# A change to a kernel

A Trainium2 kernel in raw Bass. Each change is traced through the code before it is run; then its result is given, and at the end why.

## The inputs

The reference program's inputs, by name, type and shape:

~~~text
x: float32 [32, 64, 256]
ctx_1024: float32 [32, 1601, 256]
mask_BxSxS2_bk0: bool [32, 64, 1601]
L0_xattn_Wq: float32 [256, 256]
L0_xattn_Wk: float32 [256, 256]
L0_xattn_Wv: float32 [256, 256]
L0_attn_in_proj_w: float32 [1024, 256]
L0_attn_conv_w: float32 [512, 4]
L0_attn_conv_b: float32 [512]
L0_attn_x_proj_w: float32 [33, 512]
L0_attn_A_log: float32 [512, 16]
L0_attn_D_param: float32 [512]
L0_attn_dt_w: float32 [512, 1]
L0_attn_dt_b: float32 [512]
L0_attn_out_w: float32 [256, 512]
L0_attn_ln_g: float32 [512]
L0_attn_ln_b: float32 [512]
L0_ffn_gate_weight: float32 [8, 256]
L0_ffn_shared_gate_up: float32 [1876, 256]
L0_ffn_shared_down: float32 [256, 938]
L0_ffn_experts_gate_up: float32 [8, 1876, 256]
L0_ffn_experts_down: float32 [8, 256, 938]
~~~

## The kernel

This version passes the check below. Parts that the changes do not touch are left out, as marked.

~~~python
from contextlib import ExitStack
import numpy as np
import concourse.bass as bass
from concourse import mybir
F32 = mybir.dt.float32
BF16 = mybir.dt.bfloat16
F16 = mybir.dt.float16
U8 = mybir.dt.uint8
U32 = mybir.dt.uint32
ALU = mybir.AluOpType
ACT = mybir.ActivationFunctionType
AX = mybir.AxisListType
P = 128
BATCH, SEQ, DIM = 32, 64, 256
TOKENS = BATCH * SEQ
TILES = TOKENS // P
HALVES = DIM // P
CTX = 1601
KROWS = CTX // P
KREST = CTX - KROWS * P
KT = KROWS + 1
INNER, STATE, TAPS = 512, 16, 4
Q = INNER // P
CHUNK = 512
CHUNKS = TOKENS // CHUNK
CB = CHUNK // SEQ
PADDED = SEQ + TAPS - 1
EXPERTS, TOPK, FF = 8, 2, 938
FP = 118
FG = 8
SLOTS = 256
SLOT_TILES = TOKENS * TOPK // SLOTS + EXPERTS - 1
# ... lines 33 to 36 left out
        self.sem, self.n = sem, 0
# ... lines 38 to 41 left out
def build(nc, x, ctx_rows, mask_t, wq, wk, wv_t, in_w_t, conv_w, conv_b, bc_w_t, dt_row_t, a_log,
# ... lines 43 to 46 left out
    def sem(name):
        stage_sems.append(nc.alloc_semaphore(name=name))
        return stage_sems[-1]
# ... lines 50 to 53 left out
    def sb(stack, name, shape, dt=F32):
        return stack.enter_context(nc.sbuf_tensor(name, shape, dt))
    with keep:
        xres = sb(keep, "xres", [P, TILES, DIM])
        xnT = sb(keep, "xnT", [P, HALVES, TOKENS])
        ident = sb(keep, "ident", [P, P])
# ... lines 60 to 63 left out
        banks = [keep.enter_context(nc.psum_tensor(f"bank{i}", [P, 512], F32)) for i in range(8)]
        ten_rows = [None]
        xs_rows = nc.dram_tensor("xs_rows", (SLOT_TILES * SLOTS, DIM), F32, kind="Internal").ap()
        ys_rows = nc.dram_tensor("ys_rows", (SLOT_TILES * SLOTS, DIM), F32, kind="Internal").ap()
        def layernorm(tag, stack, before=None):
            xn = sb(stack, f"xn_{tag}", [P, TILES, DIM])
# ... lines 70 to 72 left out
            xn_ready, turned, bank_free = sem(f"xn_ready_{tag}"), sem(f"turned_{tag}"), sem(f"turn_free_{tag}")
            def vector(dve):
                for i in range(TILES):
                    if before:
                        before(dve, i)
                    dve.bn_stats(stats[:, i, :], xres[:, i, :]).then_inc(stats_done, 1)
# ... lines 79 to 82 left out
                dve.reciprocal(rstd[:, :], rstd[:, :]).then_inc(rstd_done, 1)
                dve.wait_ge(rstd_done, 1)
                for i in range(TILES):
                    dve.tensor_scalar(xn[:, i, :], xres[:, i, :], meanvar[:, i, 0:1], rstd[:, i:i + 1],
                                      ALU.subtract, ALU.mult).then_inc(xn_ready, 1)
            def scalar(act):
                act.wait_ge(aggr_done, TILES)
                act.activation(rstd[:, :], meanvar[:, :, 1], ACT.Sqrt, bias=epsc[:, 0:1]).then_inc(std_done, 1)
                for g in range(TILES // 2):
                    act.wait_ge(turned, g + 1)
                    act.copy(xnT[:, :, g * 2 * P:(g + 1) * 2 * P],
                             banks[g % 2][:, :].rearrange("p (h t) -> p h t", h=HALVES)).then_inc(bank_free, 1)
            def tensor(pe):
                for g in range(TILES // 2):
                    pe.wait_ge(xn_ready, 2 * g + 2)
                    if g >= 2:
                        pe.wait_ge(bank_free, g - 1)
                    for h in range(HALVES):
                        for t in range(2):
                            at = (h * 2 + t) * P
                            last = pe.transpose(banks[g % 2][:, at:at + P],
                                                xn[:, 2 * g + t, h * P:(h + 1) * P], ident[:, :])
                    last.then_inc(turned, 1)
# ... lines 106 to 112 stand in the diff
                wk_sb = sb(first, "wk_sb", [P, HALVES, DIM])
                wqk = sb(first, "wqk", [P, HALVES, DIM])
                x_in = [sem(f"x_in{i}") for i in range(4)]
                zero = sb(first, "zero", [P, DIM])
# ... lines 117 to 123 stand in the diff
                with nc.Block() as block:
                    @block.sync
                    def _(sp):
                        for c in range(4):
                            sp.dma_start(xres[:, c * nx:(c + 1) * nx, :],
                                         x[c * nx * P:(c + 1) * nx * P, :].rearrange("(i p) d -> p i d", p=P)
                                         ).then_inc(x_in[c], 16)
                        sp.dma_start(ident[:, :], ident_in).then_inc(ident_in_s, 16)
                        for dst, src in ((wq_sb, wq), (wk_sb, wk), (wv_sb, wv_t)):
                            sp.dma_start(dst[:, :, :], src.rearrange("(h p) d -> p h d", p=P)).then_inc(w_in, 16)
                        sp.wait_ge(zero_set, 1)
                        sp.dma_start(xs_rows.rearrange("(p r) d -> p r d", p=P),
                                     zero[:, :].unsqueeze(1).broadcast_to([P, SLOT_TILES * SLOTS // P, DIM])).then_inc(xs_zeroed, 16)
                        sp.wait_ge(w_in, 48)
                        sp.wait_ge(xs_zeroed, 16)
                    @block.vector
                    def _(dve):
# ... lines 141 to 146 stand in the diff
                        sca(act)
                        for k in range(HALVES):
                            act.wait_ge(wqk_done, k + 1)
                            act.copy(wqk[:, k, :], banks[2 + k][:, 0:DIM]).then_inc(wqk_copied, 1)
# ... lines 151 to 157 stand in the diff
                        pe.wait_ge(w_in, 48)
                        ten(pe)
                        for k in range(HALVES):
                            for h in range(HALVES):
                                mm = pe.matmul(banks[2 + k][:, 0:DIM], wq_sb[:, h, k * P:(k + 1) * P], wk_sb[:, h, :],
                                               start=(h == 0), stop=(h == HALVES - 1))
                            mm.then_inc(wqk_done, 1)
                        pe.wait_ge(wqk_copied, HALVES)
                        pe.wait_ge(ln_copied, TILES // 2)
# ... lines 167 to 386 stand in the diff
            cw = sb(st, "cw", [P, Q, TAPS])
            cb = sb(st, "cb", [P, Q])
            bc_w = sb(st, "bc_w", [P, Q, 2 * STATE])
            dt_row = sb(st, "dt_row", [P, Q, P])
            a_neg = sb(st, "a_neg", [P, Q, STATE])
            dpar = sb(st, "dpar", [P, Q])
            dtw = sb(st, "dtw", [P, Q])
            dtb = sb(st, "dtb", [P, Q])
            out_w = sb(st, "out_w", [P, Q, DIM])
# ... lines 396 to 399 left out
            sel = sb(st, "sel", [6 * STATE, 2 * STATE, P // 2], U32)
# ... lines 401 to 412 left out
            with nc.Block() as block:
                @block.sync
                def _(sp):
                    for dst, src in loads:
                        with nc.allow_non_contiguous_dma("a few small vectors"):
                            sp.dma_start(dst[tuple([slice(None)] * len(dst.shape))], src).then_inc(weights_in, 16)
                    sp.wait_ge(weights_in, 16 * len(loads))
                @block.vector
                def _(dve):
# ... lines 422 to 424 left out
                    for q in range(Q):
                        dve.tensor_scalar(d_diag[:, q, :], ident[:, :], dpar[:, q:q + 1], None, ALU.mult).then_inc(small_set, 1)
                @block.scalar
                def _(act):
                    sca(act)
                    act.wait_ge(weights_in, 16 * len(loads))
                    act.activation(a_neg[:, :, :], a_neg[:, :, :], ACT.Exp).then_inc(a_exp, 1)
                    act.wait_ge(a_exp, 1)
                    act.mul(a_neg[:, :, :], a_neg[:, :, :], -1.0).then_inc(a_done, 1)
# ... lines 434 to 438 left out
            xb = sb(st, "xb", [P, Q, CHUNK])
            sz = sb(st, "sz", [P, Q, CHUNK])
            dt = sb(st, "dt", [P, Q, CHUNK])
            xdt = sb(st, "xdt", [P, Q, CHUNK])
            tmp = sb(st, "tmp", [P, Q, CHUNK])
            tmp2 = sb(st, "tmp2", [P, Q, CHUNK])
            tmp3 = sb(st, "tmp3", [P, Q, CHUNK])
            small = sb(st, "small", [P, Q, CHUNK], U8)
            bc_parts = sb(st, "bc_parts", [6 * STATE, CHUNK], BF16)
            bc_mid = sb(st, "bc_mid", [2 * STATE, CHUNK], BF16)
# ... lines 449 to 478 left out
            with nc.Block() as block:
                @block.tensor
                def _(pe):
# ... lines 482 to 498 left out
                    def chunk(c, first=False):
                        for k in range(2 * Q):
# ... lines 501 to 507 left out
                            for h in range(HALVES):
                                mm = pe.matmul(banks[b][:, :], in_w[:, h, k * P:(k + 1) * P],
                                               xnT[:, h, bass.ds(c * CHUNK, CHUNK)], start=(h == 0), stop=(h == HALVES - 1))
                            mm.then_inc(in_done[b], 1)
                        pe.wait_ge(in_copied[0], 2 * c + 2)
                        pe.wait_ge(in_copied[1], 2 * c + 2)
                        for q in range(Q):
                            pe.wait_ge(xb_ready, Q * c + q + 1)
                            mm = pe.matmul(banks[0][:, :], dt_row[:, q, :], xb[:, q, :], start=(q == 0), stop=(q == Q - 1))
                        mm.then_inc(dt_done, 1)
                        for q in range(Q):
                            mm = pe.matmul(banks[1][0:2 * STATE, :], bc_w[:, q, :], xb[:, q, :], start=(q == 0), stop=(q == Q - 1))
                        mm.then_inc(bc_done, 1)
# ... lines 521 to 538 left out
                        for q in range(Q):
                            pe.wait_ge(y_copied, Q * c + q + 1)
                            mm = pe.matmul(banks[0][:, :], mean_w[:, :], yc[:, q, :], start=(q == 0), stop=(q == Q - 1))
                        mm.then_inc(mean_done, 1)
                        for q in range(Q):
                            pe.wait_ge(sq_ready, Q * c + q + 1)
                            mm = pe.matmul(banks[1][:, :], mean_w[:, :], sq[:, q, :], start=(q == 0), stop=(q == Q - 1))
                        mm.then_inc(var_done, 1)
                        pe.wait_ge(yfin, Q * c + Q)
                        for t in range(CHUNK // P):
                            if t >= 2:
                                pe.wait_ge(op_added, 4 * c + t - 1)
                            for q in range(Q):
                                mm = pe.matmul(banks[2 + t % 2][:, 0:DIM], yc[:, q, t * P:(t + 1) * P], out_w[:, q, :],
                                               start=(q == 0), stop=(q == Q - 1))
                            mm.then_inc(op_done, 1)
# ... lines 555 to 559 left out
                def _(act):
                    def states(c, j, s, first=False):
# ... lines 562 to 566 left out
                        act.copy(b_sb[s][:, :], BB[s][:, :]).then_inc(b_copied[s], 1)
                        for q in range(Q):
                            if q == 0 and not first:
                                act.wait_ge(h_ready[s], Q * k)
                            act.activation(dA[s][:, q, :, 1:SEQ], dt[:, q, :].rearrange("p (b l) -> p b l", l=SEQ)[:, :, 1:SEQ],
                                           ACT.Exp, scale=a_neg[:, q, bass.ds(n, 1)]).then_inc(dA_ready[s], 1)
                    def chunk(c, first=False):
                        for k in range(2 * Q):
                            b, q = k % 4, k % Q
                            act.wait_ge(in_done[b], 2 * c + k // 4 + 1)
                            if k < Q:
                                if k == 0 and not first:
                                    act.wait_ge(conv_done, Q * c)
                                act.copy(xpad[:, q, :, TAPS - 1:PADDED],
                                         banks[b][:, :].rearrange("p (b l) -> p b l", l=SEQ)).then_inc(in_copied[b], 1)
# ... lines 582 to 624 left out
                def _(dve):
# ... lines 626 to 639 left out
                    def chunk(c, first=False):
# ... lines 641 to 653 left out
                        hi, mid, lo = (bc_parts[2 * STATE * k:2 * STATE * (k + 1), :] for k in range(3))
                        base = 5 * c
# ... lines 656 to 667 left out
                        steps = 7 * c
# ... lines 669 to 698 left out
                        for t in range(CHUNK // P):
                            dve.wait_ge(op_done, 4 * c + t + 1)
                            rows = xres[:, bass.ds(4 * c + t, 1), :].rearrange("p o d -> p (o d)")
# ... lines 702 to 725 left out
        with ExitStack() as st:
            X = EXPERTS
# ... lines 728 to 734 left out
            xh = [sb(st, f"xn_{n}", [P, HALVES, TOKENS], F16) for n in ("hi", "lo")]
            raw = [sb(st, f"raw_gu{h}", [P, 2 * FG * FP]) for h in range(HALVES)] + [sb(st, "raw_down", [FP, FG, DIM])]
            gu = [[sb(st, f"gu_{n}{w}", [P, HALVES, 2 * FG * FP], F16) for n in ("hi", "lo")] for w in range(2)]
            down = [[sb(st, f"down_{n}{w}", [FP, FG, DIM], F16) for n in ("hi", "lo")] for w in range(2)]
# ... lines 739 to 759 left out
            before = sb(small_st, "before", [P, X, TILES])
# ... lines 761 to 777 left out
            with nc.Block() as block:
# ... lines 779 to 797 left out
                def _(pe):
# ... lines 799 to 801 left out
                    for t in range(TILES):
                        for h in range(HALVES):
                            mm = pe.matmul(banks[2][:, t * X:(t + 1) * X], xnT[:, h, t * P:(t + 1) * P],
# ... lines 805 to 895 left out
            xsT = [[sb(st, f"xsT_{n}{p}", [P, HALVES, SLOTS], F16) for n in ("hi", "lo")] for p in range(2)]
            sg = [sb(st, f"sg{b}", [FP, 2, SLOTS]) for b in range(2)]
            h32 = [sb(st, f"h32_{b}", [FP, 2, SLOTS]) for b in range(2)]
            hh = [[sb(st, f"h_{n}{p}", [FP, FG, SLOTS], F16) for n in ("hi", "lo")] for p in range(2)]
# ... lines 900 to 915 left out
            GB, UB, DB, TB = banks[0:2], banks[2:4], banks[4:6], banks[6:8]
# ... lines 917 to 982 left out
                    def wait(semaphore, n):
                        if not (isinstance(n, int) and n <= 0):
                            pe.wait_ge(semaphore, n)
                    def turn(c, p):
                        pe.wait_ge(xs_in[p], 16 * c + 16)
                        wait(xs_lo[p], c)
                        for h in range(HALVES):
                            for t in range(2):
                                at = (h * 2 + t) * P
                                mm = pe.transpose(TB[p][:, at:at + P], xs_in_sb[p][:, t, h * P:(h + 1) * P], ident[:, :])
                        mm.then_inc(xs_turned[p], 1)
# ... lines 994 to 1016 left out
                    def project(m, p, u, w):
                        pe.wait_ge(w_lo[2], u + 1)
                        for b in range(2):
                            pe.wait_ge(h_lo[b], 2 * m + 2)
                        for t in range(2):
                            wait(d_taken[t], m)
                            n = 0
                            for g in range(FG):
                                for wp, hp in PASSES:
                                    mm = pe.matmul(DB[t][:, 0:DIM], hh[p][hp][:, g, t * P:(t + 1) * P], down[w][wp][:, g, :],
                                                   start=(n == 0), stop=(n == 3 * FG - 1))
                                    n += 1
                            mm.then_inc(d_done[t], 1)
# ... lines 1030 to 1040 left out
                    def wait(semaphore, n):
                        if not (isinstance(n, int) and n <= 0):
                            act.wait_ge(semaphore, n)
# ... lines 1044 to 1083 left out
                    def wait(semaphore, n):
                        if not (isinstance(n, int) and n <= 0):
                            dve.wait_ge(semaphore, n)
# ... lines 1087 to 1191 left out
~~~

## The check

Each version is built for the chip and then run in the instruction-level simulator with its race detector on. The run must end, and the outputs must be finite and agree with the reference within bounds. A version can fail by a data race, a semaphore race, a deadlock, NaN or inf, wrong values, a read of memory that it has not written, or a refusal by the build. The simulator fills memory that was never written with NaN and refuses most reads of bytes that still belong to an earlier tile.

## Change 1, to the kernel above

~~~diff
--- before.py
+++ after.py
@@ -106,7 +106,7 @@
             return vector, scalar, tensor, bank_free
         att = ExitStack()
         with att:
-            qkT = sb(att, "qkT", [P, HALVES, TOKENS])
+            qk = [sb(att, f"qk_{n}", [P, HALVES, TOKENS], F16) for n in ("hi", "lo")]
             wv_sb = sb(att, "wv_sb", [P, HALVES, DIM])
             with ExitStack() as first:
                 wq_sb = sb(first, "wq_sb", [P, HALVES, DIM])
@@ -117,7 +117,7 @@
                 zero_set, xs_zeroed = sem("zero_set"), sem("xs_zeroed")
                 ident_in_s, w_in, eps_set = sem("ident_loaded"), sem("attention_weights_loaded"), sem("eps_set")
                 wqk_done, wqk_copied = sem("wqk_done"), sem("wqk_copied")
-                qk_done, qk_copied = sem("qk_done"), sem("qk_copied")
+                qk_done, qk_hi, qk_lo = sem("qk_done"), sem("qk_hi"), sem("qk_lo")
                 nx = TILES // 4
                 vec, sca, ten, ln_copied = layernorm(
                     "a", first, lambda dve, i: dve.wait_ge(x_in[i // nx], 16) if i % nx == 0 else None)
@@ -141,6 +141,11 @@
                         dve.memset(epsc[:, :], EPS).then_inc(eps_set, 1)
                         dve.memset(zero[:, :], 0.0).then_inc(zero_set, 1)
                         vec(dve)
+                        for n in range(HALVES * CHUNKS):
+                            h, c = n % HALVES, n // HALVES
+                            dve.wait_ge(qk_hi, n + 1)
+                            dve.tensor_tensor(qk[1][:, h, c * CHUNK:(c + 1) * CHUNK], banks[4 + n % 4][:, :],
+                                              qk[0][:, h, c * CHUNK:(c + 1) * CHUNK], ALU.subtract).then_inc(qk_lo, 1)
                     @block.scalar
                     def _(act):
                         act.wait_ge(eps_set, 1)
@@ -151,7 +156,7 @@
                         for n in range(HALVES * CHUNKS):
                             h, c = n % HALVES, n // HALVES
                             act.wait_ge(qk_done, n + 1)
-                            act.copy(qkT[:, h, c * CHUNK:(c + 1) * CHUNK], banks[4 + n % 4][:, :]).then_inc(qk_copied, 1)
+                            act.copy(qk[0][:, h, c * CHUNK:(c + 1) * CHUNK], banks[4 + n % 4][:, :]).then_inc(qk_hi, 1)
                     @block.tensor
                     def _(pe):
                         pe.wait_ge(ident_in_s, 16)
@@ -167,220 +172,310 @@
                         for n in range(HALVES * CHUNKS):
                             h, c = n % HALVES, n // HALVES
                             if n >= 4:
-                                pe.wait_ge(qk_copied, n - 3)
+                                pe.wait_ge(qk_lo, n - 3)
                             for k in range(HALVES):
                                 mm = pe.matmul(banks[4 + n % 4][:, :], wqk[:, k, h * P:(h + 1) * P],
                                                xnT[:, k, c * CHUNK:(c + 1) * CHUNK],
                                                start=(k == 0), stop=(k == HALVES - 1))
                             mm.then_inc(qk_done, 1)
             with ExitStack() as st:
-                ctx_sb = [sb(st, f"ctx{s}", [P, KT, DIM]) for s in range(2)]
-                ctxT = [sb(st, f"ctxT{s}", [P, KT * HALVES, P]) for s in range(2)]
-                mask_words = [sb(st, f"mask{s}", [P, KT, SEQ // 4], U32) for s in range(2)]
+                RAW, NAT, TWO = 2, 4, 2
+                raw = [sb(st, f"ctx_raw{n}", [P, KT, DIM]) for n in range(RAW)]
+                nat = [[sb(st, f"ctx_{x}{n}", [P, KT, DIM], F16) for x in ("hi", "lo")] for n in range(NAT)]
+                ctxT = [sb(st, f"ctxT{n}", [P, KT * HALVES, 2, P], F16) for n in range(TWO)]
+                mask_words = [sb(st, f"mask{n}", [P, KT, SEQ // 4], U32) for n in range(NAT)]
                 mask_sb = [m[:, :, :].bitcast(U8) for m in mask_words]
-                sc = [sb(st, f"scores{s}", [P, KT, SEQ]) for s in range(2)]
-                rowmax = [sb(st, f"rowmax{s}", [P, KT]) for s in range(2)]
-                rowsum = [sb(st, f"rowsum{s}", [P, KT]) for s in range(2)]
-                rowinv = [sb(st, f"rowinv{s}", [P, KT]) for s in range(2)]
+                sc = [sb(st, f"scores{n}", [P, KT, SEQ]) for n in range(TWO)]
+                pr = [[sb(st, f"probs_{x}{n}", [P, KT, SEQ], F16) for x in ("hi", "lo")] for n in range(TWO)]
+                rowmax = [sb(st, f"rowmax{n}", [P, KT]) for n in range(TWO)]
+                rowsum = [sb(st, f"rowsum{n}", [P, KT]) for n in range(TWO)]
+                rowinv = [sb(st, f"rowinv{n}", [P, KT]) for n in range(TWO)]
                 fill = sb(st, "fill", [P, KT, SEQ])
-                pcT = sb(st, "pcT", [P, HALVES, P])
+                ident16 = sb(st, "ident16", [P, P], F16)
+                pcT = [sb(st, f"pcT{n}", [P, HALVES, P]) for n in range(TWO)]
+                SB, TB, PB, OB = banks[0:2], banks[2:6], banks[6], banks[7]
+                TB16 = [t[:, :].bitcast(F16) for t in TB]
+                ident16_set = sem("ident16_set")
                 own_turn = sem("own_turn")
                 cleared, fill_set = sem("padding_cleared"), sem("fill_set")
-                ctx_in = [sem(f"ctx_in{s}") for s in range(2)]
-                turned = [sem(f"ctx_turned{b}") for b in range(2)]
-                turn_free = [sem(f"turn_bank_free{b}") for b in range(2)]
-                s_done = [sem(f"scores_done{s}") for s in range(2)]
-                s_copied = [sem(f"scores_copied{s}") for s in range(2)]
-                s_masked = [sem(f"scores_masked{s}") for s in range(2)]
-                s_max = [sem(f"scores_max{s}") for s in range(2)]
-                s_shift = [sem(f"scores_shifted{s}") for s in range(2)]
-                s_exp = [sem(f"scores_exp{s}") for s in range(2)]
-                s_sum = [sem(f"scores_sum{s}") for s in range(2)]
-                s_inv = [sem(f"scores_inverse{s}") for s in range(2)]
-                p_ready = [sem(f"probs_ready{s}") for s in range(2)]
+                ctx_in = [sem(f"ctx_in{n}") for n in range(RAW)]
+                nat_hi_b, nat_hi_a = sem("ctx_hi_b"), sem("ctx_hi_a")
+                nat_lo_b, nat_lo_a = sem("ctx_lo_b"), sem("ctx_lo_a")
+                turned = sem("ctx_turned")
+                ev_act, ev_dve = sem("turned_copied_act"), sem("turned_copied_dve")
+                s_done, s_copied, s_masked = sem("scores_done"), sem("scores_copied"), sem("scores_masked")
+                s_max, s_shift, s_exp = sem("scores_max"), sem("scores_shifted"), sem("scores_exp")
+                s_sum, s_inv, p_full = sem("scores_sum"), sem("scores_inverse"), sem("probs_full")
+                p_hi, p_lo = sem("probs_hi"), sem("probs_lo")
                 pv_done, pv_copied = sem("pv_done"), sem("pv_copied")
                 o_done, o_added = sem("attention_out_done"), sem("attention_out_added")
-                GROUPS = [list(range(g, min(g + 4, KT * HALVES))) for g in range(0, KT * HALVES, 4)]
+                BLOCKS = KT * HALVES * 2
+                PER = 8
+                GROUPS = [(g, min(g + PER, BLOCKS)) for g in range(0, BLOCKS, PER)]
                 NG = len(GROUPS)
+                BY_ACT = (2, 5)
+                BY_DVE = tuple(g for g in range(NG) if g not in BY_ACT)
                 PARTS = [(0, 7), (7, KT)]
-                PAIRS = BATCH // 2
+                A, B = (0, 6), (6, KT)
+                P_SCALE = 4096.0
+                def wait(engine, semaphore, n):
+                    if not (isinstance(n, int) and n <= 0):
+                        engine.wait_ge(semaphore, n)
+                def steps(engine, step):
+                    head, tail = 2, BATCH - 2
+                    for k in range(-2, head):
+                        step(0, 0, k)
+                    with engine.Fori(0, (tail - head) // NAT) as j:
+                        for c in range(NAT):
+                            step(NAT * j, NAT // 2 * j, head + c)
+                    for k in range(tail, BATCH + 1):
+                        step(0, 0, k)
+                def exists(base, c):
+                    return not isinstance(base, int) or 0 <= c < BATCH
+                def copied(engine, base, c, g):
+                    while g < 0:
+                        g, c = g + NG, c - 1
+                    by, s_ = (BY_ACT, ev_act) if g in BY_ACT else (BY_DVE, ev_dve)
+                    wait(engine, s_, base * len(by) + c * len(by) + by.index(g) + 1 if exists(base, c) else 0)
                 with nc.Block() as block:
                     @block.sync
                     def _(sp):
-                        sp.wait_ge(cleared, 4)
-                        def load(i, s):
-                            base = (2 * i + s) * CTX
-                            rows, rest = bass.ds(base, KROWS * P), bass.ds(base + KROWS * P, KREST)
-                            sp.dma_start(ctx_sb[s][:, 0:KROWS, :],
-                                         ctx_rows[rows, :].rearrange("(p t) d -> p t d", t=KROWS)).then_inc(ctx_in[s], 16)
-                            sp.dma_start(mask_words[s][:, 0:KROWS, :],
-                                         mask_t[rows, :].rearrange("(p t) q -> p t q", t=KROWS)).then_inc(ctx_in[s], 16)
-                            sp.dma_start(ctx_sb[s][0:KREST, KROWS, :], ctx_rows[rest, :]).then_inc(ctx_in[s], 16)
-                            sp.dma_start(mask_words[s][0:KREST, KROWS, :], mask_t[rest, :]).then_inc(ctx_in[s], 16)
-                        load(0, 0)
-                        load(0, 1)
-                        with sp.Fori(1, PAIRS) as i:
-                            for s in range(2):
-                                sp.wait_ge(pv_done, 2 * i + s - 1)
-                                sp.wait_ge(s_masked[s], 2 * i)
-                                load(i, s)
+                        def load(base, c):
+                            n, m = c % RAW, c % NAT
+                            first = (base + c) * CTX
+                            rows, rest = bass.ds(first, KROWS * P), bass.ds(first + KROWS * P, KREST)
+                            wait(sp, nat_lo_a, base + c - 1)
+                            wait(sp, nat_lo_b, base + c - 1)
+                            wait(sp, s_masked, 2 * base + 2 * c - 6)
+                            sp.dma_start(raw[n][:, 0:KROWS, :],
+                                         ctx_rows[rows, :].rearrange("(p t) d -> p t d", t=KROWS)).then_inc(ctx_in[n], 16)
+                            sp.dma_start(mask_words[m][:, 0:KROWS, :],
+                                         mask_t[rows, :].rearrange("(p t) q -> p t q", t=KROWS)).then_inc(ctx_in[n], 16)
+                            sp.dma_start(raw[n][0:KREST, KROWS, :], ctx_rows[rest, :]).then_inc(ctx_in[n], 16)
+                            sp.dma_start(mask_words[m][0:KREST, KROWS, :], mask_t[rest, :]).then_inc(ctx_in[n], 16)
+                        sp.wait_ge(cleared, RAW + NAT)
+                        for b in range(NAT):
+                            load(0, b)
+                        with sp.Fori(0, BATCH // NAT - 1) as j:
+                            for c in range(NAT):
+                                load(NAT * j, NAT + c)
                     @block.vector
                     def _(dve):
-                        for s in range(2):
-                            dve.memset(ctx_sb[s][:, KROWS, :], 0.0).then_inc(cleared, 1)
-                            dve.memset(mask_words[s][:, KROWS, :], 0).then_inc(cleared, 1)
+                        for n in range(RAW):
+                            dve.memset(raw[n][:, KROWS, :], 0.0).then_inc(cleared, 1)
+                        for n in range(NAT):
+                            dve.memset(mask_words[n][:, KROWS, :], 0).then_inc(cleared, 1)
                         dve.memset(fill[:, :, :], 1e-9).then_inc(fill_set, 1)
+                        dve.tensor_copy(ident16[:, :], ident[:, :]).then_inc(ident16_set, 1)
                         dve.wait_ge(fill_set, 1)
-                        def softmax(i, s):
-                            for n, (a, b) in enumerate(PARTS):
-                                k = 2 * i + n + 1
-                                view = sc[s][:, a:b, :]
-                                if n == 0:
-                                    dve.wait_ge(ctx_in[s], 64 * i + 64)
-                                dve.wait_ge(s_copied[s], k)
-                                dve.sem_inc(own_turn, 1)
-                                dve.copy_predicated(view, mask_sb[s][:, a:b, :], fill[:, a:b, :]).then_inc(s_masked[s], 1)
-                                dve.wait_ge(s_masked[s], k)
-                                dve.tensor_reduce(rowmax[s][:, a:b], view, AX.X, ALU.max).then_inc(s_max[s], 1)
-                            for n, (a, b) in enumerate(PARTS):
-                                k = 2 * i + n + 1
-                                view = sc[s][:, a:b, :]
-                                dve.wait_ge(s_exp[s], k)
-                                dve.tensor_reduce(rowsum[s][:, a:b], view, AX.X, ALU.add).then_inc(s_sum[s], 1)
-                                dve.wait_ge(s_sum[s], k)
-                                dve.reciprocal(rowinv[s][:, a:b], rowsum[s][:, a:b]).then_inc(s_inv[s], 1)
-                                dve.wait_ge(s_inv[s], k)
-                                dve.tensor_tensor(view, view, rowinv[s][:, a:b].unsqueeze(2).broadcast_to([P, b - a, SEQ]),
-                                                  ALU.mult).then_inc(p_ready[s], 1)
-                        def add_out(i):
-                            dve.wait_ge(o_done, i + 1)
-                            dve.tensor_tensor(xres[:, bass.ds(i, 1), :].rearrange("p o d -> p (o d)"),
-                                              xres[:, bass.ds(i, 1), :].rearrange("p o d -> p (o d)"),
-                                              banks[7][:, 0:DIM], ALU.add).then_inc(o_added, 1)
-                        softmax(0, 0)
-                        with dve.Fori(0, PAIRS - 1) as i:
-                            softmax(i, 1)
-                            softmax(i + 1, 0)
-                            add_out(i)
-                        softmax(PAIRS - 1, 1)
-                        add_out(PAIRS - 1)
+                        def mask_max(base, c, n):
+                            a, b = PARTS[n]
+                            k = 2 * base + 2 * c + n + 1
+                            view = sc[c % TWO][:, a:b, :]
+                            dve.wait_ge(s_copied, k)
+                            dve.sem_inc(own_turn, 1)
+                            dve.copy_predicated(view, mask_sb[c % NAT][:, a:b, :], fill[:, a:b, :]).then_inc(s_masked, 1)
+                            dve.wait_ge(s_masked, k)
+                            dve.tensor_reduce(rowmax[c % TWO][:, a:b], view, AX.X, ALU.max).then_inc(s_max, 1)
+                        def sums(base, c, n):
+                            a, b = PARTS[n]
+                            k = 2 * base + 2 * c + n + 1
+                            dve.wait_ge(s_exp, k)
+                            dve.tensor_reduce(rowsum[c % TWO][:, a:b], sc[c % TWO][:, a:b, :], AX.X, ALU.add).then_inc(s_sum, 1)
+                            dve.wait_ge(s_sum, k)
+                            dve.reciprocal(rowinv[c % TWO][:, a:b], rowsum[c % TWO][:, a:b]).then_inc(s_inv, 1)
+                        def low(base, c, n):
+                            a, b = PARTS[n]
+                            dve.wait_ge(p_hi, 2 * base + 2 * c + n + 1)
+                            dve.scalar_tensor_tensor(pr[c % TWO][1][:, a:b, :], sc[c % TWO][:, a:b, :], P_SCALE,
+                                                     pr[c % TWO][0][:, a:b, :], ALU.mult, ALU.subtract).then_inc(p_lo, 1)
+                        def turned_out(base, c, groups):
+                            for g in groups:
+                                a, b = GROUPS[g]
+                                if g == 0:
+                                    wait(dve, s_done, 2 * base + 2 * c - 2)
+                                dve.wait_ge(turned, NG * base + NG * c + g + 1)
+                                dve.tensor_copy(ctxT[c % TWO][:, a // 2:b // 2, :, :],
+                                                TB16[(NG * c + g) % 4][:, 0:(b - a) * P]
+                                                .rearrange("p (b x k) -> p b x k", x=2, k=P)).then_inc(ev_dve, 1)
+                        def step(base, half, c):
+                            if exists(base, c):
+                                dve.wait_ge(ctx_in[c % RAW], 64 * half + 64 * (c // 2) + 64)
+                                mask_max(base, c, 0)
+                                mask_max(base, c, 1)
+                            if exists(base, c + 1):
+                                turned_out(base, c + 1, (0, 1))
+                            if exists(base, c):
+                                sums(base, c, 0)
+                            if exists(base, c + 1):
+                                turned_out(base, c + 1, (3,))
+                            if exists(base, c):
+                                sums(base, c, 1)
+                            if exists(base, c + 1):
+                                turned_out(base, c + 1, (4,))
+                            if exists(base, c + 2):
+                                d = c + 2
+                                a, b = B
+                                dve.wait_ge(nat_hi_b, base + d + 1)
+                                dve.tensor_tensor(nat[d % NAT][1][:, a:b, :], raw[d % RAW][:, a:b, :], nat[d % NAT][0][:, a:b, :],
+                                                  ALU.subtract).then_inc(nat_lo_b, 1)
+                            if exists(base, c + 1):
+                                turned_out(base, c + 1, (6,))
+                            if exists(base, c):
+                                low(base, c, 0)
+                                low(base, c, 1)
+                            if c % 2 == 0 and exists(base, c - 2):
+                                i = half + c // 2 - 1
+                                dve.wait_ge(o_done, i + 1)
+                                rows = xres[:, bass.ds(i, 1), :].rearrange("p o d -> p (o d)")
+                                dve.tensor_tensor(rows, rows, OB[:, 0:DIM], ALU.add).then_inc(o_added, 1)
+                        steps(dve, step)
+                        i = BATCH // 2 - 1
+                        dve.wait_ge(o_done, i + 1)
+                        dve.tensor_tensor(xres[:, i, :], xres[:, i, :], OB[:, 0:DIM], ALU.add).then_inc(o_added, 1)
                     @block.gpsimd
                     def _(pool):
-                        def shift(i, s):
-                            for n, (a, b) in enumerate(PARTS):
-                                k = 2 * i + n + 1
-                                view = sc[s][:, a:b, :]
-                                pool.wait_ge(s_max[s], k)
-                                pool.tensor_tensor(view, view, rowmax[s][:, a:b].unsqueeze(2).broadcast_to([P, b - a, SEQ]),
-                                                   ALU.subtract).then_inc(s_shift[s], 1)
-                        with pool.Fori(0, PAIRS) as i:
-                            shift(i, 0)
-                            shift(i, 1)
+                        def shift(base, c, n):
+                            a, b = PARTS[n]
+                            view = sc[c % TWO][:, a:b, :]
+                            pool.wait_ge(s_max, 2 * base + 2 * c + n + 1)
+                            pool.tensor_tensor(view, view, rowmax[c % TWO][:, a:b].unsqueeze(2).broadcast_to([P, b - a, SEQ]),
+                                               ALU.subtract).then_inc(s_shift, 1)
+                        def normalize(base, c, n):
+                            a, b = PARTS[n]
+                            view = sc[c % TWO][:, a:b, :]
+                            pool.wait_ge(s_inv, 2 * base + 2 * c + n + 1)
+                            pool.tensor_tensor(view, view, rowinv[c % TWO][:, a:b].unsqueeze(2).broadcast_to([P, b - a, SEQ]),
+                                               ALU.mult).then_inc(p_full, 1)
+                        def step(base, half, c):
+                            if exists(base, c):
+                                shift(base, c, 0)
+                                shift(base, c, 1)
+                                normalize(base, c, 0)
+                                normalize(base, c, 1)
+                            if exists(base, c + 2):
+                                d = c + 2
+                                a, b = A
+                                pool.wait_ge(nat_hi_a, base + d + 1)
+                                pool.tensor_tensor(nat[d % NAT][1][:, a:b, :], raw[d % RAW][:, a:b, :], nat[d % NAT][0][:, a:b, :],
+                                                   ALU.subtract).then_inc(nat_lo_a, 1)
+                        steps(pool, step)
                     @block.scalar
                     def _(act):
-                        def turn_out(i, s):
-                            for g, blocks in enumerate(GROUPS):
-                                n = s * NG + g
-                                act.wait_ge(turned[n % 2], NG * i + n // 2 + 1)
-                                act.copy(ctxT[s][:, blocks[0]:blocks[-1] + 1, :],
-                                         banks[n % 2][:, 0:len(blocks) * P].rearrange("p (b k) -> p b k", k=P)
-                                         ).then_inc(turn_free[n % 2], 1)
-                        def copy_scores(i, s, first=False):
-                            for n, (a, b) in enumerate(PARTS):
-                                k = 2 * i + n + 1
-                                act.wait_ge(s_done[s], k)
-                                if n == 0 and not first:
-                                    act.wait_ge(pv_done, 2 * i + s - 1)
-                                act.mul(sc[s][:, a:b, :], banks[2 + 2 * s + n][:, 0:(b - a) * SEQ]
-                                        .rearrange("p (t q) -> p t q", q=SEQ), DIM ** -0.5).then_inc(s_copied[s], 1)
-                        def exps(i, s):
-                            for n, (a, b) in enumerate(PARTS):
-                                k = 2 * i + n + 1
-                                view = sc[s][:, a:b, :]
-                                act.wait_ge(s_shift[s], k)
-                                act.activation(view, view, ACT.Exp).then_inc(s_exp[s], 1)
-                        def pv_out(i, s, first=False):
-                            act.wait_ge(pv_done, 2 * i + s + 1)
-                            if s == 0 and not first:
-                                act.wait_ge(o_done, i)
-                            act.copy(pcT[:, :, s * SEQ:(s + 1) * SEQ],
-                                     banks[6][:, 0:HALVES * SEQ].rearrange("p (h q) -> p h q", q=SEQ)
-                                     ).then_inc(pv_copied, 1)
-                        def pair(i, first=False, last=False):
-                            exps(i, 0)
-                            turn_out(i, 1)
-                            copy_scores(i, 1, first)
-                            pv_out(i, 0, first)
-                            exps(i, 1)
-                            if not last:
-                                turn_out(i + 1, 0)
-                                copy_scores(i + 1, 0)
-                            pv_out(i, 1)
-                        turn_out(0, 0)
-                        copy_scores(0, 0, first=True)
-                        pair(0, first=True)
-                        with act.Fori(1, PAIRS - 1) as i:
-                            pair(i)
-                        pair(PAIRS - 1, last=True)
+                        def copy_scores(base, c, n):
+                            a, b = PARTS[n]
+                            act.wait_ge(s_done, 2 * base + 2 * c + n + 1)
+                            wait(act, p_lo, 2 * base + 2 * c - 2)
+                            act.mul(sc[c % TWO][:, a:b, :], SB[n][:, 0:(b - a) * SEQ]
+                                    .rearrange("p (t q) -> p t q", q=SEQ), DIM ** -0.5).then_inc(s_copied, 1)
+                        def exps(base, c, n):
+                            a, b = PARTS[n]
+                            view = sc[c % TWO][:, a:b, :]
+                            act.wait_ge(s_shift, 2 * base + 2 * c + n + 1)
+                            act.activation(view, view, ACT.Exp).then_inc(s_exp, 1)
+                        def high(base, c, n):
+                            a, b = PARTS[n]
+                            act.wait_ge(p_full, 2 * base + 2 * c + n + 1)
+                            wait(act, pv_done, base + c - 1)
+                            act.mul(pr[c % TWO][0][:, a:b, :], sc[c % TWO][:, a:b, :], P_SCALE).then_inc(p_hi, 1)
+                        def rows_hi(base, half, c, tiles, done):
+                            a, b = tiles
+                            act.wait_ge(ctx_in[c % RAW], 64 * half + 64 * (c // 2) + 64)
+                            wait(act, pv_done, base + c - 3)
+                            act.copy(nat[c % NAT][0][:, a:b, :], raw[c % RAW][:, a:b, :]).then_inc(done, 1)
+                        def turned_out(base, c, g):
+                            a, b = GROUPS[g]
+                            act.wait_ge(turned, NG * base + NG * c + g + 1)
+                            act.copy(ctxT[c % TWO][:, a // 2:b // 2, :, :], TB16[(NG * c + g) % 4][:, 0:(b - a) * P]
+                                     .rearrange("p (b x k) -> p b x k", x=2, k=P)).then_inc(ev_act, 1)
+                        def step(base, half, c):
+                            if exists(base, c):
+                                copy_scores(base, c, 0)
+                                copy_scores(base, c, 1)
+                            if exists(base, c + 2):
+                                rows_hi(base, half, c + 2, B, nat_hi_b)
+                            if exists(base, c):
+                                exps(base, c, 0)
+                            if exists(base, c + 1):
+                                turned_out(base, c + 1, 2)
+                            if exists(base, c):
+                                exps(base, c, 1)
+                            if exists(base, c + 1):
+                                turned_out(base, c + 1, 5)
+                            if exists(base, c + 2):
+                                rows_hi(base, half, c + 2, A, nat_hi_a)
+                            if exists(base, c):
+                                high(base, c, 0)
+                                high(base, c, 1)
+                            if exists(base, c - 1):
+                                d = c - 1
+                                pair = half + d // 2
+                                act.wait_ge(pv_done, base + d + 1)
+                                if d % 2 == 0:
+                                    wait(act, o_done, pair - 1)
+                                act.mul(pcT[d // 2 % TWO][:, :, d % 2 * SEQ:(d % 2 + 1) * SEQ],
+                                        PB[:, 0:HALVES * SEQ].rearrange("p (h q) -> p h q", q=SEQ),
+                                        1.0 / P_SCALE).then_inc(pv_copied, 1)
+                        steps(act, step)
                     @block.tensor
                     def _(pe):
-                        def turn(i, s, first=False):
-                            pe.wait_ge(ctx_in[s], 64 * i + 64)
-                            for g, blocks in enumerate(GROUPS):
-                                n = s * NG + g
-                                if not (first and n < 2):
-                                    pe.wait_ge(turn_free[n % 2], NG * i + n // 2)
-                                for at, blk in enumerate(blocks):
-                                    t, h = blk // HALVES, blk % HALVES
-                                    mm = pe.transpose(banks[n % 2][:, at * P:(at + 1) * P],
-                                                      ctx_sb[s][:, t, h * P:(h + 1) * P], ident[:, :])
-                                mm.then_inc(turned[n % 2], 1)
-                        def scores(i, s, first=False):
-                            for n in (s * NG + NG - 1, s * NG + NG - 2):
-                                pe.wait_ge(turn_free[n % 2], NG * i + n // 2 + 1)
-                            if not first:
-                                pe.wait_ge(s_copied[s], 2 * i)
+                        PASSES = ((0, 0), (0, 1), (1, 0))
+                        def scores(base, c):
+                            copied(pe, base, c, NG - 1)
+                            copied(pe, base, c, BY_ACT[-1])
+                            wait(pe, s_copied, 2 * base + 2 * c)
                             for n, (a, b) in enumerate(PARTS):
                                 for t in range(a, b):
+                                    i = 0
                                     for h in range(HALVES):
-                                        mm = pe.matmul(banks[2 + 2 * s + n][:, (t - a) * SEQ:(t - a + 1) * SEQ],
-                                                       ctxT[s][:, t * HALVES + h, :],
-                                                       qkT[:, h, bass.ds((2 * i + s) * SEQ, SEQ)],
-                                                       start=(h == 0), stop=(h == HALVES - 1))
-                                mm.then_inc(s_done[s], 1)
-                        def weigh(i, s, first=False):
-                            pe.wait_ge(p_ready[s], 2 * i + 2)
-                            if not (first and s == 0):
-                                pe.wait_ge(pv_copied, 2 * i + s)
+                                        for cp, qp in PASSES:
+                                            mm = pe.matmul(SB[n][:, (t - a) * SEQ:(t - a + 1) * SEQ],
+                                                           ctxT[c % TWO][:, t * HALVES + h, cp, :],
+                                                           qk[qp][:, h, bass.ds((base + c) * SEQ, SEQ)],
+                                                           start=(i == 0), stop=(i == 3 * HALVES - 1))
+                                            i += 1
+                                mm.then_inc(s_done, 1)
+                        def turn(base, c):
+                            pe.wait_ge(nat_lo_a, base + c + 1)
+                            for g, (a, b) in enumerate(GROUPS):
+                                if a // 4 >= B[0] or b // 4 >= B[0]:
+                                    pe.wait_ge(nat_lo_b, base + c + 1)
+                                copied(pe, base, c, g - 4)
+                                for i in range(a, b):
+                                    t, h, x = i // 4, i // 2 % 2, i % 2
+                                    mm = pe.transpose(TB16[(NG * c + g) % 4][:, (i - a) * P:(i - a + 1) * P],
+                                                      nat[c % NAT][x][:, t, h * P:(h + 1) * P], ident16[:, :])
+                                mm.then_inc(turned, 1)
+                        def weigh(base, c):
+                            pe.wait_ge(p_lo, 2 * base + 2 * c + 2)
+                            wait(pe, pv_copied, base + c)
                             for h in range(HALVES):
+                                i = 0
                                 for t in range(KT):
-                                    mm = pe.matmul(banks[6][:, h * SEQ:(h + 1) * SEQ], ctx_sb[s][:, t, h * P:(h + 1) * P],
-                                                   sc[s][:, t, :], start=(t == 0), stop=(t == KT - 1))
+                                    for cp, pp in PASSES:
+                                        mm = pe.matmul(PB[:, h * SEQ:(h + 1) * SEQ], nat[c % NAT][cp][:, t, h * P:(h + 1) * P],
+                                                       pr[c % TWO][pp][:, t, :], start=(i == 0), stop=(i == 3 * KT - 1))
+                                        i += 1
                             mm.then_inc(pv_done, 1)
-                        def project(i, first=False):
+                        def project(i, n):
                             pe.wait_ge(pv_copied, 2 * i + 2)
-                            if not first:
-                                pe.wait_ge(o_added, i)
+                            wait(pe, o_added, i)
                             for h in range(HALVES):
-                                mm = pe.matmul(banks[7][:, 0:DIM], pcT[:, h, :], wv_sb[:, h, :],
+                                mm = pe.matmul(OB[:, 0:DIM], pcT[n][:, h, :], wv_sb[:, h, :],
                                                start=(h == 0), stop=(h == HALVES - 1))
                             mm.then_inc(o_done, 1)
-                        def pair(i, first=False, last=False):
-                            turn(i, 1, first)
-                            scores(i, 1, first)
-                            weigh(i, 0, first)
-                            if not last:
-                                turn(i + 1, 0)
-                                scores(i + 1, 0)
-                            weigh(i, 1)
-                            project(i, first)
-                        pe.wait_ge(fill_set, 1)
-                        turn(0, 0, first=True)
-                        scores(0, 0, first=True)
-                        pair(0, first=True)
-                        with pe.Fori(1, PAIRS - 1) as i:
-                            pair(i)
-                        pair(PAIRS - 1, last=True)
+                        def step(base, half, c):
+                            if c % 2 == 1 and exists(base, c - 3):
+                                project(half + c // 2 - 1, (c // 2 - 1) % TWO)
+                            if exists(base, c):
+                                scores(base, c)
+                            if exists(base, c + 1):
+                                turn(base, c + 1)
+                            if exists(base, c - 1):
+                                weigh(base, c - 1)
+                        pe.wait_ge(ident16_set, 1)
+                        steps(pe, step)
+                        project(BATCH // 2 - 1, (BATCH // 2 - 1) % TWO)
         end_of_stage()
         with ExitStack() as st:
             in_w = sb(st, "in_w", [P, HALVES, 2 * INNER])
~~~

### Trace

1. The hunks in order.
 - Hunk 1: `qkT` (F32) becomes `qk` hi/lo in F16, the same bytes in total.
 - Hunk 2: `qk_copied` becomes `qk_hi` and `qk_lo`.
 - Hunk 3: the vector engine writes `qk[1]` as bank minus hi.
 - Hunk 4: the scalar engine writes `qk[0]`.
 - Hunk 5: the tensor engine waits on `qk_lo`, and the attention block is rewritten. It has `raw` (2), `nat` hi/lo (4), `ctxT` (2, F16), `pr`, `pcT` (2), banks SB 0-1, TB 2-5, PB 6, OB 7, single counting semaphores, and a loop `steps` with head 2 and tail 30.

2. First block, `qk`. Bank 4+n%4 is rewritten at n≥4 after `pe.wait_ge(qk_lo, n - 3)`. `qk_lo` n-3 follows `qk_hi` n-3, so both readers of use n-4 are done. HALVES*CHUNKS=8. The vector loop stands after `vec(dve)` and the scalar engine has no wait on later vector work, so no cycle forms. The vector engine reads one PSUM input and one SBUF input, which is legal. The scalar and vector reads of a bank are ordered by `qk_hi`. The Block's end separates this from the next block.

3. Space per partition in the second scope, with KROWS=12, KREST=65, KT=13.
 - `raw`: 2×13×256×4=26624. `nat`: 8×13×256×2=53248. `ctxT`: 2×26×2×128×2=26624.
 - `mask`: 4×13×64=3328. `sc`: 2×13×64×4=6656. `pr`: 4×1664=6656. `fill`: 3328. `ident16`: 256. `pcT`: 2×1024=2048. Row statistics: about 312.
 - Sum about 129080. `qk` is 2×2×2048×2=16384 and `wv_sb` 2048. `xres` 16384, `xnT` 16384, `ident` 512.
 - Total about 180.8 KB of about 208 KiB (212992); unseen `keep` tensors are small parameters. There is room.

4. `steps`: head=2, tail=30, (30-2)/4=7 trips. k=-2..1 is static, then j=0..6 with c'=2..5 and base 4j, covering batches 2..29, then 30, 31, 32. In the loop `exists` is true for all c. Largest trip: base 24, c=5, batch 29, c+2=31. Smallest: c-2=0. All valid. `half`=2j and half+c//2 equals batch//2. Modulo 2 and 4 are unchanged by base. `(NG*c+g)%4` with base a multiple of 4 holds too.

5. BLOCKS=52, PER=8, so NG=7; the last group is (48,52). Eight F16 blocks of 128 take 1024×2=2048 bytes, one bank. BY_DVE=(0,1,3,4,6), as the vector order shows. `TB16[...][:, at]` writes are F16 transposes with unit step and even lengths, so every element lands at its own address. Output dtype equals input dtype, as a transpose needs. A full group is a..b; ctxT a//2..b//2 gives 4 rows of (2,P). Block i has t=i//4, h=i//2%2, x=i%2; row i//2=2t+h. This matches `t * HALVES + h, cp`.

6. Does the turn bank free in time? Group g of c uses bank (7c+g)%4; the previous user is group g-4. `copied(pe, base, c, g-4)`: for g=0, g-4=-3 gives g=4, c-1, count base*5+(c-1)*5+3+1. Correct. For c=0 with g<4, c=-1 does not exist in the static case. In the loop it exists. The count of ev_act is 2 per batch: correct. Each of the single counters is incremented by one engine in order, so a reached value names a prefix.

7. `ctxT[c%2]` overwrite. Vector g==0 waits `s_done` ≥ 2c-2 for batch c, that is, scores of c-2 finished (2(c-2)+2). The scalar groups 2 and 5 write `ctxT` for c+1 without an `s_done` wait of their own, but the scalar queue has earlier done `copy_scores(c)`, which waits `s_done` 2c+2, covering c-1. For static c=-1 and 0 nothing has read that `ctxT` buffer yet. On the vector side, g=1 onwards follow the wait in the same queue.

8. Scores read `ctxT`: waits for group 6 (vector, the last) and group 5 (scalar, the last). Both cover all groups. `s_copied` ≥ 2c frees both SB banks of c-1. Within `scores`, the scalar engine reads SB[0] while the tensor engine writes SB[1]: different banks. Part 0 takes 7×64=448 columns, part 1 takes 384.

9. `start=` semantics: in SB, each t opens a group with start in the same bank, clearing the bits of earlier columns, but those groups are complete, so only bits are lost. The same holds in PB for h=1. 26×3 passes per h are sequential: fine.

10. `sc[c%2]` rewrite by `copy_scores(c)`: waits `p_lo` ≥ 2c-2, all low of c-2. `low` is the last reader and follows `p_hi`, so the scalar reader is done too. `pr[c%2][0]` rewrite waits `pv_done` ≥ c-1, i.e. weigh of c-2. `pr[..][1]` by `low` follows `p_hi`. `rowmax` of c against the pool's read of c-2: `p_lo` implies it. `rowinv` rewrite comes after normalize c-2 by the same chain.

11. `sums`: the vector engine writes `rowinv` after `s_sum`; the pool normalizes `sc` after `s_inv`, whose chain includes the reduce. High waits `p_full`. Range: probabilities ×4096 at most 4096 fits F16. The residual is F16 and may go subnormal, losing little. The context hi part is about 1e-3 relative and the lo part corrects it. Dropping lo·lo costs about 1e-7. `1.0 / P_SCALE` restores the scale.

12. `nat[c%4]` rewrite: `rows_hi` of d waits `pv_done` ≥ d-3, weigh of d-4 complete. Turns of d-4 precede it in PE order and completion. The lo half follows hi. In the scalar engine: step c writes d=c+2, waiting `pv_done` ≥ c-1, weigh(c-2), issued by PE in step c-1. Can that stall? PE step c-1: scores(c-1), turn(c), weigh(c-2). All feed from earlier scalar steps, including `pv_copied` ≥ c-2, done in scalar step c-2.

13. `raw[c%2]` load: waits `nat_lo_a`, `nat_lo_b` ≥ c-1, so both of c-2 are done, and each follows its hi copy. Mask: `s_masked` ≥ 2c-6 = 2(c-4)+2. Load c needs mask of c-4. `ctx_in`: four DMAs of 16 per load, 64 each. Load c is issued only after lo of c-2, whose hi waited the full 64×(c//2), so increments of the two loads never overlap on one semaphore. Is vector's mask wait on `ctx_in[c%2]` at 64(c//2)+64 possibly racing with a later increment? It is issued in step c, whereas load c+2 may already have begun adding: load c+2 waits lo of c. Lo_b of c is issued by vector in step c-2, and the value is past the threshold before that; a later increment only raises it. The semaphore is at 64(c//2)+64 or more already, so the wait is met by load c's own increments. Memory order is carried through scalar and `nat_lo`.

14. Does the loop of engines deadlock at step c?
 - Scalar: copy_scores(c), hi_b(c+2), exps 0, turned 2 of c+1, exps 1, turned 5, hi_a, high, pv_out(c-1).
 - Vector: mask_max(c) twice, turned 0, 1, sums 0, turned 3, sums 1, turned 4, lo_b(c+2), turned 6, low, and at even c the add with its `o_done` wait.
 - PE: project, scores(c), turn(c+1), weigh(c-1).
 - Turn(c+1) needs `nat_lo_a` c+2, pool step c-1. Group 4 needs group 0 copied, group 6 needs group 2. Scalar's exps 0 comes from shift, before. Turned 6 needs PE group 6, which needs group 2 copied. Scalar turned 5 needs group 5, needing vector group 1. Sums 1 needs exps 1, after turned 2. No backward edge appears.
 - hi_b(c+2) needs load c+2, which needs lo of c from step c-2, and `s_masked` ≥ 2c-2, step c-2. Fine.

15. Which step first meets project? PE step c odd projects pair half+c//2-1: c=3 gives pair 0, needing `pv_copied` 2, scalar step 2. In loop c=3, exists(base,0). Static k=1: c-3=-2, skipped. At c=31 pair 14; pair 15 after. Vector adds in even c: c=2 adds pair 0, waiting `o_done` 1.

16. But project(0) is issued by PE in step 3, and vector's wait stands at the end of step 2. Does PE reach step 3's project without vector step 3? It needs weigh(1) in PE step 2, needing `p_lo` 4 (vector step 1), then scalar step 2's pv_out(1), which waits on `high(2)` earlier, needing `p_full` from the pool. All precede the add. The vector `low(2)` comes before the add. PE is free: no cycle. At c=32 the add is pair 15-... i = 32//2-1-... `half + c // 2 - 1`=15 at k=32, and `exists(0,30)` is true.17. Step 16's last line needs checking against the tail. `for k in range(tail, BATCH + 1)` runs k=30, 31, 32. The guard `c % 2 == 0 and exists(base, c - 2)` is met at k=2 (pair 0), through k=30 (pair 14), and at k=32 (pair 15, since 0≤30<32). After `steps(dve, step)`, the printed lines set `i = BATCH // 2 - 1`=15, wait `o_done` ≥ 16 and add `OB` to `xres[:, 15, :]` once more. PE issues 16 projects: pairs 0..14 at c=3..31, and 15 after its `steps`. So `o_done` ends at 16, both waits are met, and vector adds pair 15 twice; `o_added` ends at 17.

18. Is the second add ordered behind the first? The first writes `xres[:, 15, :]` and increments `o_added`. Between them stands only `dve.wait_ge(o_done, i + 1)` at 16, already met, and nothing waits on `o_added`. The second reads and writes the same bytes. The Trainium skill's VectorE page says that the pipeline drain does not make a same-engine read-after-write safe without a semaphore. Elsewhere this code does wait on its own increments: `dve.wait_ge(rstd_done, 1)`, `dve.wait_ge(s_masked, k)`. The pair is therefore an unordered access to the same SBUF bytes, on every schedule.

19. Ranking. The repeated add is certain. It has two faces: unordered read and write of `xres[:, 15, :]`, met when the second add executes in the attention stage, and a doubled attention output for batches 30 and 31, seen only when outputs are compared. With the race detector on, the race should be reported first; failing that, wrong values would follow. No other fault was found in the buffers, banks or counts. The forecast is a data race on `xres` at the vector queue's tail.

Verdict before the run: it fails with a data race (chance of passing: 4 in 100).

### Result

The version failed with a data race.

~~~text
RaceCondition: Single-core race (core 0)
READ(xres) without proper synchronization with prior op WRITE(xres) which is DVE instruction #595, but this READ is only synchronized with DVE instructions through #594.
Prior Instruction I-855 : DVE TensorTensor wait:S[attention_out_done]>=16 out=[dt.float32@xres_set+3840:[[4096, 128], [1, 256]]] in=[dt.float32@xres_set+3840:[[4096, 128], [1, 256]], dt.float32@bank7_set:[[512, 128], [1, 256]]] op=AluOpType.add  update:S[attention_out_added]++1
Current Instruction I-857 : DVE TensorTensor wait:S[attention_out_done]>=16 out=[dt.float32@xres_set+3840:[[4096, 128], [1, 256]]] in=[dt.float32@xres_set+3840:[[4096, 128], [1, 256]], dt.float32@bank7_set:[[512, 128], [1, 256]]] op=AluOpType.add  update:S[attention_out_added]++1
~~~

## Trying a fix

Steps 17 and 18 found it: I-855 is the add of pair 15 at k=32, I-857 the repeat after `steps(dve, step)`. Both wait `attention_out_done` at 16 and touch `xres_set+3840`, row 15. The repeat is surplus and must go; a wait would still leave the row doubled.

~~~diff
--- before.py
+++ after.py
@@ -331,7 +331,4 @@
                                 dve.tensor_tensor(rows, rows, OB[:, 0:DIM], ALU.add).then_inc(o_added, 1)
                         steps(dve, step)
-                        i = BATCH // 2 - 1
-                        dve.wait_ge(o_done, i + 1)
-                        dve.tensor_tensor(xres[:, i, :], xres[:, i, :], OB[:, 0:DIM], ALU.add).then_inc(o_added, 1)
                     @block.gpsimd
                     def _(pool):
~~~

The even steps 2 to 32 add pairs 0 to 15 once each, so `o_added` ends at 16. `project(15)` waits only for 15 and does not need the removed add, and the add at k=32 still waits for 16 projects. No space changes. The simulator had already run past the main loop to the queue's tail. What remains is a value error or a fault in a later stage that the race hid, which looks unlikely. Chance of passing: 93 in 100.

The patched version passed the check.

The run confirms that dropping the repeat is enough in the simulator; the patched version was not run on a chip. The patch cures the fault and gives up nothing. The forecast's "waits only for 15" holds for `o_added` alone: `pe.wait_ge(pv_copied, 2 * i + 2)` also asks for 32. Keeping the epilogue and making the guarded add skip k=32 would be the other place to mend.

## Why change 1 failed

The deciding rule is the message's and the Trainium skill's: same-engine order does not make a read-after-write safe. In the old kernel, `dve.Fori(0, PAIRS - 1)` ended at pair 14 and one `add_out(PAIRS - 1)` followed, so no row was added twice. On a chip the attention output of tile 15 would be added twice in most columns (not run), so a run is harmed.

The trace in hindsight. The forecast of the trace was right; steps 17 and 18 decided it. Two steps are false. Step 6 says that for g=0, g-4 is -3 and gives g=4 with a count ending in 3+1; it is -4, which gives g=3 of batch c-1, and `by.index(3)` in `BY_DVE` is 2, so the count ends in 2+1 (the printed figures are those of g=1), and the code is right either way. Step 9 says "26×3 passes per h"; the loop over `KT` gives 13×3=39, matching `stop=(i == 3 * KT - 1)`. Step 18's "nothing waits on `o_added`" holds for the value 16; `wait(pe, o_added, i)` waits for values up to 15. Step 3's "unseen `keep` tensors are small parameters" rests on left-out lines. The pass settles, for the simulator, step 16's question whether the add's `o_done` wait can stall against a later project: the patched version keeps the adds at even c and ends. The doubled values, named second in step 19, were not reached by the failing run; the patched version adds pair 15 once and its outputs agree.

To carry over. When a loop is re-cut into a head, body and tail with a separate epilogue, list which index each guarded step handles at the last tail trip, and check that the epilogue does not repeat one.
